# A change to a kernel

A Trainium2 kernel in raw Bass. Each change is traced through the code before it is run; then its result is given, and at the end why.

## The inputs

From the reference program:

~~~python
kernel_name = 'mk_gnn_resnorm_d4_gnn_r16_a645b5'
~~~

The reference program's inputs, by name, type and shape:

~~~text
x: float32 [3125, 64]
src: int32 [100000]
dst: int32 [100000]
edge_attr_4: float32 [100000, 4]
edge_type_9: int32 [100000]
node_vec: float32 [3125]
L0_gnn_Wq: float32 [64, 64]
L0_gnn_bq: float32 [64]
L0_gnn_Wk: float32 [64, 64]
L0_gnn_bk: float32 [64]
L0_gnn_Wv: float32 [64, 64]
L0_gnn_bv: float32 [64]
L0_gnn_Wo: float32 [64, 64]
L0_gnn_bo: float32 [64]
L0_gnn_Wf: float32 [64, 64]
L0_gnn_bf: float32 [64]
L0_gnn_gamma: float32 [64]
L0_gnn_beta: float32 [64]
L1_gnn_W: float32 [64, 64]
L1_gnn_We: float32 [3, 64]
L1_gnn_be: float32 [64]
L1_gnn_Wpre: float32 [192, 64]
L1_gnn_bpre: float32 [64]
L1_gnn_Wpost: float32 [832, 64]
L1_gnn_bpost: float32 [64]
L1_gnn_Wih: float32 [64, 192]
L1_gnn_bih: float32 [192]
L1_gnn_Whh: float32 [64, 192]
L1_gnn_bhh: float32 [192]
L2_gnn_W1a: float32 [64, 128]
L2_gnn_b1a: float32 [128]
L2_gnn_W1b: float32 [128, 128]
L2_gnn_b1b: float32 [128]
L2_gnn_W2a: float32 [128, 128]
L2_gnn_b2a: float32 [128]
L2_gnn_W2b: float32 [128, 128]
L2_gnn_b2b: float32 [128]
L2_gnn_Wlin: float32 [128, 64]
L2_gnn_blin: float32 [64]
L3_gnn_weights: float32 [3, 18, 64, 64]
L3_gnn_biases: float32 [3, 18, 64]
~~~

## The kernel

This version passes the check below. Parts that the changes do not touch are left out, as marked.

~~~python
from contextlib import ExitStack, nullcontext
import concourse.bass as bass
from concourse import mybir
F32 = mybir.dt.float32
BF16 = mybir.dt.bfloat16
I32 = mybir.dt.int32
I16 = mybir.dt.int16
U8 = mybir.dt.uint8
ALU = mybir.AluOpType
ACT = mybir.ActivationFunctionType
X_AXIS = mybir.AxisListType.X
P = 128
N, E, C, R = 3125, 100000, 64, 9
NB = 25
NP = NB * P
NV = N // NB
HEADS, HD = 4, 16
SLOTS = 16
REC = 6
EP, EW = 80, 1250
ROW = 125
NROW = E // ROW
NSTAGE = 2
# ... lines 24 to 31 stand in the diff
KV = 2 * C + 3
# ... lines 33 to 38 left out
def build(nc, a, out):
    dram = lambda name, shape, dt=F32: nc.dram_tensor(name, shape, dt, kind="Internal").ap()
# ... lines 41 to 43 left out
    sorted_dst = dram("sorted_dst", [E, 1], I32)
    sorted_rec = dram("sorted_rec", [E, REC], I32)
    tmin_tab = dram("tmin_tab", [NROW], I16)
# ... lines 47 to 52 stand in the diff
    x2_tab = dram("x2_tab", [NP, C])
    h1_tab = dram("h1_tab", [NP, 2 * C])
    cnt_tab = dram("cnt_tab", [NP, R])
    with ExitStack() as ctx:
        sb = lambda name, shape, dt=F32: ctx.enter_context(nc.sbuf_tensor(name, shape, dt))
        sem = lambda name: ctx.enter_context(nc.semaphore(name))
        arena = sb("arena", [P, 26600])
        def at(off, parts, *shape, dt=F32):
            n = 1
            for s in shape:
                n *= s
            v = arena[0:parts, off:off + n]
            if dt != F32:
                v = v.bitcast(dt)
            if len(shape) == 2:
                v = v.rearrange("p (a b) -> p a b", b=shape[1])
            if len(shape) == 3:
                v = v.rearrange("p (a b c) -> p a b c", b=shape[1], c=shape[2])
            return v
# ... lines 72 to 87 left out
        G = [at(0, P, SLOTS, KV), at(GBUF, P, SLOTS, KV)]
# ... lines 89 to 91 left out
        weighted = [at(6208, P, SLOTS, C + HEADS), at(21754, P, SLOTS, C + HEADS)]
        ownR = at(7296, P, NB, 3 * C)
        accV = at(12100, P, NB, C + HEADS)
# ... lines 95 to 102 stand in the diff
        accS = at(17300, P, NB, 2 * C)
# ... lines 104 to 123 left out
        T1 = sb("T1", [P, NP])
        T2 = sb("T2", [P, NP])
# ... lines 126 to 138 left out
        codes = sb("codes", [P, NB, 3])
        identB = sb("identB", [P, P], BF16)
# ... lines 141 to 153 left out
        oh_lo = sb("oh_lo", [ROW, 2, 4, P], BF16)
        oh_hi = sb("oh_hi", [ROW, 2, 4, NB * R], BF16)
# ... lines 156 to 162 stand in the diff
        slotI = sb("slotI", [P, SLOTS], I32)
# ... lines 164 to 172 left out
        reach = sb("reach", [P, BINS + 1])
# ... lines 174 to 178 left out
        smallI = sb("smallI", [P, 6, NB], I32)
        infoR = sb("infoR", [P, NB, 3], I32)
        bcast = sb("bcast", [NB, 2, P])
        cum = sb("cum", [P, 3, NB])
# ... lines 183 to 188 left out
        totI = sb("totI", [P, 3], I32)
        totF = sb("totF", [P, 2])
        nv = sb("nv", [P, NB])
        lsum = sb("lsum", [P, 2])
        ones = sb("ones", [P, P])
# ... lines 194 to 214 left out
        tp = ctx.enter_context(nc.psum_tensor("tp", [P, 2, 512], F32))
        mm = ctx.enter_context(nc.psum_tensor("mm", [P, 2, 512], F32))
        l3 = ctx.enter_context(nc.psum_tensor("l3", [P, 3, 512], F32))
        hist = ctx.enter_context(nc.psum_tensor("hist", [P, 512], F32))
# ... lines 219 to 221 left out
        w_in = sem("w_in")
# ... lines 223 to 258 stand in the diff
        attrsT_full, attrsT_ready, edge_terms = (sem(n) for n in ("attrsT_full", "attrsT_ready", "edge_terms"))
        lin_ready, lin_out = sem("lin_ready"), [sem(f"lin_out{u}") for u in range(2)]
        index_in, index_used = [sem(f"index_in{u}") for u in range(2)], sem("index_used")
        attrs_in = [sem(f"attrs_in{u}") for u in range(2)]
        h_ready, sq_ready, sums_full, hmax_ready, hmin_ready, sums_used = (
            sem(n) for n in ("h_ready", "sq_ready", "sums_full", "hmax_ready", "hmin_ready", "sums_used"))
# ... lines 265 to 296 left out
        recC = at(20330, EP, REC, dt=I32)
        unsorted = sb("unsorted", [P, 1], I32)
# ... lines 299 to 310 stand in the diff
        SI = lambda k: smallI[:, k, :]
# ... lines 312 to 316 left out
        def _(sp):
            dma = sp.dma_start
            row = lambda v: v.rearrange("(a n) -> a n", a=1)
            dma(dst_sb, a["dst"].rearrange("(p n) -> p n", p=EP)).then_inc(edges_in, 16)
            dst_rows = a["dst"].rearrange("(p n) -> p n", p=EP)
            dma(dst_next[0:EP - 1], dst_rows[1:, 0:1], allow_slow_non_contiguous=True).then_inc(edges_in, 16)
            dma(dst_next[EP - 1:], dst_rows[EP - 1:, EW - 1:]).then_inc(edges_in, 16)
# ... lines 324 to 331 left out
            with sp.If(flag > 0):
# ... lines 333 to 340 left out
                dma(rec_sb, sorted_rec.rearrange("(p n) c -> p n c", p=EP)).then_inc(resorted, 16)
            sp.wait_ge(dst_final, 1)
            dma(dst_tab.rearrange("(p n) -> p n", p=EP), dst_sb).then_inc(dst_out, 16)
            sp.wait_ge(tmin_cast, 1)
            dma(tmin_tab.rearrange("(p n) -> p n", p=EP), tmin_small).then_inc(tmin_out, 16)
            sp.wait_ge(tmin_out, 16)
            dma(tminB, row(tmin_tab).to_broadcast([P, NROW])).then_inc(tmin_in, 16)
            sp.wait_ge(rec_built, 1)
            dma(rec_tab[0:E, :].rearrange("(p n) c -> p n c", p=EP), rec_sb).then_inc(rec_out, 16)
            dma(rec_tab[E:, :].rearrange("(a n) c -> a (n c)", a=1), zrow[:].bitcast(I32)).then_inc(rec_out, 16)
            kv_rows = kv_tab.rearrange("(p b) c -> p b c", b=NB)
            for k, pair in enumerate(PAIRS):
# ... lines 353 to 364 stand in the diff
            sp.wait_ge(info_out, 16 * NB)
            own_rows = own_tab.rearrange("(p b) c -> p b c", b=NB)
            dma(infoR[:].bitcast(F32), own_rows[:, :, 3 * C:]).then_inc(info_in, 16)
# ... lines 368 to 374 stand in the diff
                dma(b_rows[:, pair[0]:pair[-1] + 1], sR[:, pair[0]:pair[-1] + 1]).then_inc(b_out, 16)
            def lin_rows(i, u):
                return lin_tab[u][bass.ds(i, 1)].rearrange("a p n -> (a p) n")
            def load_index(i, u):
                dma(lin[u][:, 0], lin_rows(i, u)[:, 0:SLOTS]).then_inc(index_in[u], 16)
            def load_attrs(i, u):
                dma(lin[u][:, 1:].rearrange("p k s -> p (k s)"), lin_rows(i, u)[:, SLOTS:]).then_inc(attrs_in[u], 16)
            pairs = sp.value_load(totI[0:1, 0:1], min_val=HI + 1, max_val=STEPS // 2 - 8)
            for u in range(2):
                sp.wait_ge(lin_out[u], 16 * (pairs + 1))
# ... lines 385 to 401 stand in the diff
                    if s >= 5:
                        sp.wait_ge(conv_full, s - 4)
                    dma(atL[s % 5], at_tab[s % NB]).then_inc(at_in[s % 5], 16)
        @block.gpsimd
        def _(pool):
# ... lines 407 to 455 left out
            for b in range(NB):
                pool.wait_ge(row_index, b // 5 + 1)
                gather(dstrow[:, b], dst_rows, SI(0)[:, b:b + 1]).then_inc(row_in[b // 5], 16)
# ... lines 459 to 461 left out
            pool.affine_select(out=Wslots[:], in_=Wslots[:], compare_op=ALU.is_ge, fill=0.0, base=0,
                               pattern=[[-3, SLOTS], [0, C]], channel_multiplier=1)
# ... lines 464 to 470 stand in the diff
                pool.wait_ge(stage_out[k], 16 * len(PAIRS[k::NSTAGE]))
            pool.wait_ge(rec_out, 32)
            def gather_loop(L, buf, table):
                pairs = pool.value_load(totI[0:1, 0:1], min_val=HI + 1, max_val=STEPS // 2 - 8)
# ... lines 475 to 494 left out
            pool.wait_ge(steps_in, 16)
            pool.wait_ge(codes_out, 16)
            gather_loop(LOOP0, G, kv_tab)
            pool.wait_ge(b_out, 16 * len(PAIRS))
            pairs = pool.value_load(totI[0:1, 0:1], min_val=HI + 1, max_val=STEPS // 2 - 8)
            with pool.Fori(0, pairs) as i:
                for u in range(2):
# ... lines 502 to 505 left out
                    pool.sem_inc(pool_steps, 1)
# ... lines 507 to 513 stand in the diff
                    scatter(x2_tab, infoR[:, b, 0:1], xN[:, b]).then_inc(x2_out, 16)
# ... lines 515 to 531 left out
        def _(pe):
# ... lines 533 to 561 left out
            with pe.If(flag > 0):
                with pe.Fori(0, EW) as i:
                    pe.wait_ge(column_ready, i + 1)
                    pe.matmul(l3[:, 2, 0:P], colF.to_broadcast([P, P]), ident[:], start=True, stop=True).then_inc(
# ... lines 566 to 575 left out
            pe.wait_ge(we_spread, 1)
# ... lines 577 to 611 stand in the diff
            pe.wait_ge(steps_in, 16)
# ... lines 613 to 615 left out
            pe.drain().then_inc(weighted_sums, 1)
            pe.drain().then_inc(at_full, 1)
            pairs = pe.value_load(totI[0:1, 0:1], min_val=HI + 1, max_val=STEPS // 2 - 8)
            with pe.Fori(0, pairs) as i:
                for u in range(2):
# ... lines 621 to 624 left out
                    with pe.If(new > 0):
                        pe.wait_ge(a_copied, finished(word))
# ... lines 627 to 631 left out
                    for s in range(SLOTS):
                        last = pe.matmul(wsum[u], ident[:], weighted[u][:, s], start=(s == 0), stop=(s == SLOTS - 1))
                    last.then_inc(weighted_sums, 1)
                    with pe.If(new > 0):
                        transpose_counts(finished(word))
            pe.wait_ge(ohA_ready, 2 * pairs + 1)
# ... lines 638 to 650 stand in the diff
            pe.wait_ge(mm_evac, ring["mm"])
# ... lines 652 to 654 left out
            def step1(i, u, with_hist):
                pe.wait_ge(attrs_in[u], 16 * (i + 1))
                pe.matmul(tp[0:3 * SLOTS, u, 0:P], eam[u].rearrange("p s k -> p (s k)"), ident[:],
                          start=True, stop=True).then_inc(attrsT_full, 1)
                pe.wait_ge(attrsT_ready, 2 * i + u + 1)
                pe.wait_ge(h_ready, 2 * i + u + 1)
                for j in range(2):
                    last = pe.matmul(mm[:, j, :], eaT[u], Wslots[:, 8 * j:8 * j + 8].rearrange("p s c -> p (s c)"),
                                     start=True, stop=True)
                last.then_inc(edge_terms, 1)
                for q in range(4 if with_hist else 0):
                    pe.wait_ge(hist_oh, 8 * i + 4 * u + q + 2)
                    for j in range(4):
                        last = pe.matmul(hist[:, 0:NB * R], oh_lo[:, q % 2, j], oh_hi[:, q % 2, j],
                                         start=False, stop=True, skip_group_check=True)
                    last.then_inc(hist_mm, 1)
                pe.wait_ge(sq_ready, 2 * i + u + 1)
                pe.wait_ge(sums_used, 2 * i + u + 1)
                for s in range(SLOTS):
                    last = pe.matmul(l3[:, u, 0:2 * C + R], ident[:], hh[u][:, s], start=(s == 0), stop=(s == SLOTS - 1))
                last.then_inc(sums_full, 1)
            pe.wait_ge(mm_evac, ring["mm"])
# ... lines 677 to 679 left out
            pe.matmul(l3[:, 1, 0:2 * C + R], zerosb[:, 0:P], zerosb[:, 0:2 * C + R], start=True, stop=True).then_inc(
                sums_full, 1)
            pairs = pe.value_load(totI[0:1, 0:1], min_val=HI + 1, max_val=STEPS // 2 - 8)
            with pe.Fori(0, HI) as i:
                for u in range(2):
                    step1(i, u, True)
# ... lines 686 to 692 stand in the diff
            pe.wait_ge(tp_evac, ring["tp"])
            for g in GROUPS:
# ... lines 695 to 701 stand in the diff
                for j, b in enumerate(pair):
# ... lines 703 to 708 left out
            def mlp(Wa, Wb, src, rows):
# ... lines 710 to 716 left out
                pe.wait_ge(mm_evac, ring["mm"])
            def conv(c, parts):
                pe.wait_ge(mm_evac, ring["mm"])
                pe.wait_ge(parts_ready, c + 1)
                w = parts.shape[2] * parts.shape[3]
                with pe.Fori(0, 5) as i:
                    for k in range(5):
                        pe.wait_ge(at_in[k], 16 * (i + 5 * c + 1))
                        pe.wait_ge(conv_evac, 5 * i + (k + 25 * c + 1))
                        for t in range(NB):
                            last = pe.matmul(conv_banks[k][:, 0:w], atL[k][:, cols(t)],
# ... lines 728 to 734 stand in the diff
            pe.wait_ge(z_done, 1)
# ... lines 736 to 740 left out
# ... lines 741 to 747 stand in the diff
                    pe.wait_ge(l3_used, b - 1)
                    pe.wait_ge(l3_usedA, b - 1)
                for j in range(3):
                    last = pe.matmul(rel_banks[b % 2][j][:, 0:6 * C], T1[0:C + 1, cols(b)],
                                     Wrel[:, 6 * j:6 * j + 6].rearrange("k r n -> k (r n)"), start=True, stop=True)
                last.then_inc(l3_full, 1)
        @block.scalar
        def _(act):
# ... lines 756 to 803 left out
            copy_all(T1, C)
# ... lines 805 to 822 stand in the diff
            pairs = act.value_load(totI[0:1, 0:1], min_val=HI + 1, max_val=STEPS // 2 - 8)
            with act.Fori(0, pairs) as i:
                for u in range(2):
# ... lines 826 to 837 left out
                    for j in range(0, 4, 2):
# ... lines 839 to 841 left out
                        for k in range(2):
                            last = act.activation(onehotA[:, j + k], distance[k], ACT.Relu,
# ... lines 844 to 847 left out
                    last.then_inc(ohA_ready, 1)
                    with act.If(new > 0):
                        copy_tiles(finished(word))
            act.wait_ge(ohA_summed, 2 * pairs + 1)
# ... lines 852 to 859 left out
# ... lines 860 to 867 stand in the diff
                        act.activation(rel_off[:, r], relation[u], ACT.Abs, bias=negrel[:, r:r + 1])
                    act.drain()
# ... lines 870 to 873 left out
                    for dst, bias, ready in ((hmax[u], neg[u], hmax_ready), (hmin[u], pos[u], hmin_ready)):
# ... lines 875 to 880 stand in the diff
# ... lines 881 to 917 left out
        def _(dve):
# ... lines 919 to 1036 left out
            for pair in PAIRS:
# ... lines 1038 to 1043 left out
                bank = mm[:, k % 2].rearrange("p (b c) -> p b c", c=4 * C)[:, 0:n]
# ... lines 1045 to 1048 left out
            dve.wait_ge(mm_full, ring["mm"] + 1)
            dve.tensor_copy(edgeB[:].rearrange("p a c -> p (a c)"), mm[:, ring["mm"] % 2, 0:4 * C])
            dve.tensor_copy(Wslots[:], bm(mm[0:3 * SLOTS, ring["mm"] % 2, 5 * C:6 * C], SLOTS)).then_inc(w_spread, 1)
            ts(lsum[:, 1:2], mm[:, ring["mm"] % 2, 4 * C:4 * C + 1], 1.0 / N, None, op0=ALU.mult).then_inc(mm_evac, 1)
# ... lines 1053 to 1055 left out
            for g in range(0, NB, 5):
                dve.wait_ge(row_in[g // 5], 16 * 5)
                tt(cmp_row[:, g:g + 5], dstrow[:, g:g + 5], bc(nodeF[:, g:g + 5], ROW), ALU.is_lt)
# ... lines 1059 to 1070 stand in the diff
            tt(S(END_), S(START_), S(DEG_), ALU.add)
            d()
            tt(at_least, bc(S(BIN_), BINS + 1), bm(binF[:], NB), ALU.is_ge)
            d()
# ... lines 1075 to 1081 stand in the diff
            tt(pairsN, pairsN, earlier, ALU.mult)
            infoN = ownN[:, :, 3 * C:].bitcast(I32)
            dve.tensor_copy(infoN[:, :, 0], nodeI[:])
            dve.tensor_copy(infoN[:, :, 1], S(START_))
# ... lines 1086 to 1092 stand in the diff
            d()
# ... lines 1094 to 1121 stand in the diff
            d()
            ts(SI(5)[0:NB, 0:1], S(MAXD_)[0:NB, 0:1], float(SLOTS - 1), None, op0=ALU.add)
# ... lines 1124 to 1126 left out
            dve.tensor_copy(S(NIT_)[0:NB, 0:1], SI(5)[0:NB, 1:2])
# ... lines 1128 to 1138 stand in the diff
            d()
            tt(slotOK[:], slotOK[:], bc(cum[:, 2], SLOTS), ALU.is_lt)
# ... lines 1141 to 1152 left out
            tt(fval[:, 1, 0:NB - 1], fval[:, 0, 1:NB], fval[:, 0, 0:NB - 1], ALU.subtract)
# ... lines 1154 to 1160 stand in the diff
            tt(ind3, bc(gF[:], NB), bm(cum[:, 0], SP_), ALU.is_ge)
            ts(totI[:, 0:1], totI[:, 1:2], 1, None, op0=ALU.logical_shift_right)
# ... lines 1163 to 1179 left out
            ts(tabF[:, 1], tabF[:, 1], 0.0, float(SLOTS), op0=ALU.max, op1=ALU.min)
# ... lines 1181 to 1187 stand in the diff
            dve.wait_ge(hist_in, 32)
# ... lines 1189 to 1339 left out
            zp = small[:, ZP_:ZP_ + 4, :].rearrange("p a b -> p (a b)").rearrange("p (b h) -> p b h", h=HEADS)
            ts(zp, accV[:, :, C:], 1.0, None, op0=ALU.add)
            d()
# ... lines 1343 to 1349 stand in the diff
            for g in GROUPS:
# ... lines 1351 to 1362 left out
            d()
# ... lines 1364 to 1370 stand in the diff
            for pair in PAIRS:
                k = ring["mm"]
# ... lines 1373 to 1376 left out
                dve.tensor_copy(sR[:, s], v[:, :, C:2 * C]).then_inc(ab_done, 1)
# ... lines 1378 to 1384 left out
            dve.memset(hmin[1], BIG)
# ... lines 1386 to 1391 stand in the diff
                blk = block_in(before)
                row_of = lambda acc: acc[:, bass.ds(blk, 1), :]
# ... lines 1394 to 1397 left out
                tt(v_, v_, l3[:, u:u + 1, 2 * C:2 * C + R], ALU.add).then_inc(sums_used, 1)
                dve.wait_ge(hmax_ready, g + 1)
                red_(red[:, 0:C], hmax[u].rearrange("p s c -> p c s"), X_AXIS, ALU.max)
                dve.wait_ge(hmin_ready, g + 1)
# ... lines 1402 to 1407 left out
            def step1(i, u, with_hist):
                blk = block_in(word[u])
                h = hh[u][:, :, 0:C]
                wait_rows(LOOP1, u)
                tt(h, G1[u], aR[:, bass.ds(blk, 1), :].to_broadcast([P, SLOTS, C]), ALU.add).then_inc(index_used, 1)
                dve.wait_ge(attrs_in[u], 16 * (i + 1))
                prepare_step(2 * i + u + 1, 1 - u)
                d().then_inc(LOOP1.free, 1)
                tt(h, h, bc(ewm[u], C), ALU.mult)
                d()
                dve.wait_ge(edge_terms, 2 * i + u + 1)
                tt(h, h, mm[:].rearrange("p a (s c) -> p (a s) c", c=C), ALU.add).then_inc(h_ready, 1)
                for q in range(4 if with_hist else 0):
                    dve.wait_ge(hist_mm, 8 * i + 4 * u + q + 1)
                    for j in range(4):
                        t = bass.ds(16 * (2 * i + u) + 4 * q + j, 1)
# ... lines 1424 to 1429 stand in the diff
                for u in range(2):
                    step1(i, u, True)
            with dve.Fori(HI, pairs) as i:
                for u in range(2):
# ... lines 1434 to 1439 stand in the diff
            ts(S(LOGD_), S(DEGR_), 1.0, None, op0=ALU.max)
# ... lines 1441 to 1455 left out
                tt(agg[:, :, dst], src, bm(rowsB[:, 2], NB), ALU.add)
# ... lines 1457 to 1463 stand in the diff
                s = slice(g[0], g[-1] + 1)
                v = mm[:, k % 2].rearrange("p (b c) -> p b c", c=2 * C)[:, 0:len(g)]
                tt(mpR[:, s], mpR[:, s], v[:, :, 0:C], ALU.add)
                tt(sR[:, s], v[:, :, C:2 * C], bc(S(RATIO_)[:, s], C), ALU.mult).then_inc(mm_evac, 1)
# ... lines 1468 to 1474 stand in the diff
            ask(d())
# ... lines 1476 to 1488 left out
            d()
# ... lines 1490 to 1496 stand in the diff
                dve.memset(acc, 0.0)
                begin_loop(L)
                pairs = dve.value_load(totI[0:1, 0:1], min_val=HI + 1, max_val=STEPS // 2 - 8)
# ... lines 1500 to 1555 left out
            tt(sR, sR, bm(rowsB[:, 3], NB), ALU.add)
# ... lines 1557 to 1563 stand in the diff
            cnts = cntR.rearrange("p b a r -> p b (a r)")
            red_(S(CNTT_), cnts, X_AXIS, ALU.add)
# ... lines 1566 to 1569 left out
            for lo, hi, b in ((lo, hi, b) for lo, hi in PARTS for b in range(lo, hi)):
                dve.wait_ge(l3_full, b + 1)
                for j in range(2):
                    last = tt(prodL3[b % 2][:, 6 * C * j:6 * C * (j + 1)].rearrange("p (r c) -> p r c", c=C),
# ... lines 1574 to 1609 left out
~~~

## The check

Each version is built for the chip and then run in the instruction-level simulator with its race detector on. The run must end, and the outputs must be finite and agree with the reference within bounds. A version can fail by a data race, a semaphore race, a deadlock, NaN or inf, wrong values, a read of memory that it has not written, or a refusal by the build. The simulator fills memory that was never written with NaN and refuses most reads of bytes that still belong to an earlier tile.

## Change 1, to the kernel above

~~~diff
--- before.py
+++ after.py
@@ -24,8 +24,8 @@
 STEPS = 6400
 SP_ = STEPS // P
 HI = 25
-GT = 9
-GW = GT * P
+GW = 512
+DIGITS = (0, 3, 8, 11, 16, 19, 22)
 BINS = 64
 BIG = 1.0e30
 EPS = 1e-5
@@ -47,6 +47,7 @@
     step_tab = dram("step_tab", [STEPS], I16)
     kv_tab = dram("kv_tab", [NP, KV])
     at_tab = dram("at_tab", [NB, P, NP], BF16)
+    at_pack = dram("at_pack", [NB, P, GW], I32)
     own_tab = dram("own_tab", [NP, OWN])
     b_tab = dram("b_tab", [NP, C])
     lin_tab = [dram(f"lin_tab{u}", [STEPS // 2, P, LREC]) for u in range(2)]
@@ -95,8 +96,9 @@
         onehotA = at(19450, P, 4 * GW // 2, dt=BF16).rearrange("p (s c) -> p s c", s=4)
         onehot = at(13800, P, 4 * GW, dt=BF16).rearrange("p (r s c) -> p r s c", r=2, s=4)
         colI = at(18408, P, GW // 2, dt=I16)
-        atS = at(23450, P, NP // 2, dt=BF16)
-        packed = at(25050, P, GW, dt=I32)
+        atS = at(23450, P, GW, dt=I32)
+        packed = at(25050, P, GW)
+        place = at(26190, P, NB, len(DIGITS))
         hsrc = at(19450, ROW, NROW, dt=I32)
         accMx = at(14100, P, NB, C)
         accMn = at(15700, P, NB, C)
@@ -156,7 +158,8 @@
         part = sb("hist_part", [ROW, NROW])[:]
         code = sb("hist_code", [ROW, NROW])[:]
         htyp = at(22650, ROW, NROW, dt=I32)
-        zerosb = sb("zerosb", [P, GW // 3], BF16)
+        zerosb = sb("zerosb", [P, GW], BF16)
+        edge_sums = sb("edge_sums", [P, 3, NB])
         ident = sb("ident", [P, P])
         nodeI = sb("nodeI", [P, NB], I32)
         nodeF = sb("nodeF", [P, NB])
@@ -223,36 +226,38 @@
         tmin_cast, tmin_out, tmin_in = sem("tmin_cast"), sem("tmin_out"), sem("tmin_in")
         rec_built, rec_out = sem("rec_built"), sem("rec_out")
         row_index, row_in = sem("row_index"), [sem(f"row_in{k}") for k in range(5)]
-        start_done, ends_shifted = sem("start_done"), sem("ends_shifted")
-        bins_ready, bins_summed, rank_done = sem("bins_ready"), sem("bins_summed"), sem("rank_done")
+        plan_done, STARTS, BINNED, RANKS, CODES, MAXIMA, ROUNDS, WORDS = sem("plan_done"), 1, 2, 3, 4, 5, 6, 7
+        plan_sums, ENDS, BINS_OVER, MAXIMA_T, ROUNDS_OVER = sem("plan_sums"), 1, 2, 3, 4
         info_out, info_in = sem("info_out"), sem("info_in")
-        deg_done, degT_full, nit_done, cum_full = sem("deg_done"), sem("degT_full"), sem("nit_done"), sem("cum_full")
-        steps_done, steps_out, steps_in = sem("steps_done"), sem("steps_out"), sem("steps_in")
+        steps_out, steps_in = sem("steps_out"), sem("steps_in")
         tp_full, tp_evac = sem("tp_full"), sem("tp_evac")
         mm_full, mm_evac = sem("mm_full"), sem("mm_evac")
         act_q, act_r = sem("act_q"), sem("act_r")
         stage_out = [sem(f"stage_out{k}") for k in range(NSTAGE)]
         stage_ready, we_spread = sem("stage_ready"), sem("we_spread")
         own_in = sem("own_in")
-        x1_done, x2_done, wv_done, ab_done, agg_done, out_done = (
-            sem(n) for n in ("x1_done", "x2_done", "wv_done", "ab_done", "agg_done", "out_done"))
+        x_done, X1, X2, X3 = sem("x_done"), 1, 2, 3
+        sums_done, WV, AGG, OUT = sem("sums_done"), 1, 2, 3
+        ab_done = sem("ab_done")
         b_out, x2_out, h1_out = sem("b_out"), sem("x2_out"), sem("h1_out")
         z_done = sem("z_done")
         edge_full = sem("edge_full")
         hist_in, hist_oh, hist_mm, hist_done, hist_out = (
             sem(n) for n in ("hist_in", "hist_oh", "hist_mm", "hist_done", "hist_out"))
         cnt_in = sem("cnt_in")
-        x3_done, l3_full, l3_used, final_done, final_out = (
-            sem(n) for n in ("x3_done", "l3_full", "l3_used", "final_done", "final_out"))
+        l3_full, l3_used, final_done, final_out = (sem(n) for n in ("l3_full", "l3_used", "final_done", "final_out"))
         ones_back = sem("ones_back")
         l3_usedA, counts_ready, prod_summed = sem("l3_usedA"), sem("counts_ready"), sem("prod_summed")
         pool_steps = sem("pool_steps")
-        codes_done, codes_out = sem("codes_done"), sem("codes_out")
+        codes_out = sem("codes_out")
         col_ready = sem("col_ready")
         oh_ready, oh_summed = sem("oh_ready"), sem("oh_summed")
         ohA_operands, ohA_ready, ohA_summed = sem("ohA_operands"), sem("ohA_ready"), sem("ohA_summed")
         weighted_ready, weighted_sums = sem("weighted_ready"), sem("weighted_sums")
-        a_copied, a_bytes = sem("a_copied"), sem("a_bytes")
+        a_copied = sem("a_copied")
+        pack_in, pack_split, pack_cast, at_stored = (
+            sem(n) for n in ("pack_in", "pack_split", "pack_cast", "at_stored"))
+        edges_counted, edges_known = sem("edges_counted"), sem("edges_known")
         at_full, at_ready, at_out = sem("at_full"), sem("at_ready"), sem("at_out")
         at_in = [sem(f"at_in{k}") for k in range(5)]
         parts_ready, conv_full, conv_evac = sem("parts_ready"), sem("conv_full"), sem("conv_evac")
@@ -299,12 +304,17 @@
         hsrc_q = at(20250, ROW, NROW, dt=I32)
         WMAX = 64 * (NB - 1) + 32 + SLOTS
         finished = lambda word: nc.s_assert_within(word >> 6, 1, NB - 1)
-        at_banks = [tp[:, 0], tp[:, 1], mm[:, 0], mm[:, 1]]
         rel_banks = [[l3[:, 0], l3[:, 1], l3[:, 2]], [mm[:, 0], mm[:, 1], hist[:]]]
         conv_banks = [l3[:, 0], l3[:, 1], l3[:, 2], hist[:], mm[:, 1]]
         distance = [T1[:, GW * k:GW * (k + 1)] for k in range(2)]
         wsum = [hist[:, 0:C + HEADS], hist[:, 256:256 + C + HEADS]]
-        a_blk = T2[:, 0:3 * GW // 2].bitcast(BF16).rearrange("p (k c) -> p k c", k=3)
+        a_un = T1[:, 0:NP // 2].bitcast(BF16)
+        a_un3 = a_un[:, 0:6 * GW].rearrange("p (k h c) -> p h k c", h=2, c=GW)
+        pack_sb = T1[:, NP // 2:NP // 2 + GW].bitcast(I32)
+        even_sb = T1[:, NP // 2 + GW:NP // 2 + 2 * GW].bitcast(I32)
+        odd_sb = T1[:, NP // 2 + 2 * GW:NP // 2 + 3 * GW].bitcast(I32)
+        top_sb = at(12640, P, P, dt=I32)
+        digits_of = lambda t: t.bitcast(U8).rearrange("p (c k) -> p k c", k=4)
         (K_, CNT_, START_, END_, DEG_, BIN_, BLKMAX_, RANK_, PER_, RB_, DEGR_, PTR_, REM_, MAXD_, NIT_, ZP_,
          SAFE_, HAS_, RATIO_, MU_, VAR_, STD_, LOGD_, CNTT_) = range(24)
         S = lambda k: small[:, k, :]
@@ -353,12 +363,12 @@
                 s, b = k % NSTAGE, slice(pair[0], pair[-1] + 1)
                 sp.wait_ge(stage_ready, k + 1)
                 dma(kv_rows[:, b, 0:2 * C], stage[:, s, 0:len(pair)]).then_inc(stage_out[s], 16)
-            sp.wait_ge(rank_done, 1)
+            sp.wait_ge(plan_done, RANKS)
             dma(hsrc, a["src"].rearrange("(p n) -> p n", p=ROW)).then_inc(hist_in, 16)
             dma(htyp, a["edge_type_9"].rearrange("(p n) -> p n", p=ROW)).then_inc(hist_in, 16)
-            sp.wait_ge(codes_done, 1)
+            sp.wait_ge(plan_done, CODES)
             dma(kv_rows[:, :, 2 * C:], codes[:]).then_inc(codes_out, 16)
-            sp.wait_ge(steps_done, 1)
+            sp.wait_ge(plan_done, WORDS)
             dma(step_tab.rearrange("(p n) -> p n", p=P), tabI[:]).then_inc(steps_out, 16)
             sp.wait_ge(steps_out, 16)
             dma(stepW[:], row(step_tab)).then_inc(steps_in, 16)
@@ -368,7 +378,7 @@
             dma(ownR, own_rows[:, :, 0:3 * C]).then_inc(own_in, 16)
             for b in range(NB):
                 sp.wait_ge(at_ready, b + 2)
-                dma(at_tab[b], atS).then_inc(at_out, 16)
+                dma(at_pack[b], atS).then_inc(at_out, 16)
             b_rows = b_tab.rearrange("(p b) c -> p b c", b=NB)
             for k, pair in enumerate(PAIRS):
                 sp.wait_ge(ab_done, k + 1)
@@ -385,17 +395,25 @@
             for u in range(2):
                 load_index(0, u)
                 load_attrs(0, u)
-            with sp.Fori(0, pairs - 1) as i:
+            sp.wait_ge(at_out, 16 * (NB + 1))
+            def load_step(i, u):
+                sp.wait_ge(index_used, 2 * i + u + 1)
+                load_index(i + 1, u)
+                sp.wait_ge(hmin_ready, 2 * i + u + 2)
+                load_attrs(i + 1, u)
+            with sp.Fori(0, HI) as i:
+                sp.wait_ge(pack_split, i + 1)
+                dma(pack_sb, at_pack[bass.ds(i, 1)].rearrange("a p n -> (a p) n")).then_inc(pack_in, 16)
                 for u in range(2):
-                    sp.wait_ge(index_used, 2 * i + u + 1)
-                    load_index(i + 1, u)
-                    sp.wait_ge(hmin_ready, 2 * i + u + 2)
-                    load_attrs(i + 1, u)
+                    load_step(i, u)
+            with sp.Fori(HI, pairs - 1) as i:
+                for u in range(2):
+                    load_step(i, u)
             sp.wait_ge(hist_done, 1)
             dma(cnt_tab.rearrange("(p b) c -> p b c", b=NB),
                 histo[:].rearrange("p (b c) -> p b c", c=R)).then_inc(hist_out, 16)
-            sp.wait_ge(at_out, 16 * (NB + 1))
-            sp.wait_ge(x2_done, 1)
+            sp.wait_ge(at_stored, 16 * (NB + 1))
+            sp.wait_ge(x_done, X2)
             big = sp.value_load(totI[0:1, 2:3], min_val=0, max_val=1)
             with sp.If(big < 1):
                 for s in range(2 * NB):
@@ -464,7 +482,7 @@
             pool.drain()
             pool.affine_select(out=Wslots[:], in_=Wslots[:], compare_op=ALU.is_ge, fill=0.0, base=2,
                                pattern=[[3, SLOTS], [0, C]], channel_multiplier=-1).then_inc(w_diag, 1)
-            pool.wait_ge(rank_done, 1)
+            pool.wait_ge(plan_done, RANKS)
             for b in range(NB):
                 scatter(own_tab, SI(3)[:, b:b + 1], ownN[:, b]).then_inc(info_out, 16)
             for k in range(NSTAGE):
@@ -507,7 +525,7 @@
                     for s in range(SLOTS):
                         with (pool.If(left >= s + 1) if s else nullcontext()):
                             gather(G1[u][:, s], b_tab, row_of[u][:, s:s + 1]).then_inc(LOOP1.rows_landed[u], 16)
-            pool.wait_ge(x2_done, 1)
+            pool.wait_ge(x_done, X2)
             big = pool.value_load(totI[0:1, 2:3], min_val=0, max_val=1)
             with pool.If(big > 0):
                 for b in range(NB):
@@ -577,35 +595,30 @@
             product_group([(P, (C * j, C * (j + 1)), [(WeB[:, j], Wedge[:])]) for j in range(4)]
                           + [(P, (4 * C, 4 * C + 1), [(ones[0:NV, :], lsum[0:NV, 0:1])]),
                              (3 * SLOTS, (5 * C, 6 * C), [(WeR[:].rearrange("p s k -> p (s k)"), Wedge[:])])])
-            pe.wait_ge(start_done, 1)
+            pe.wait_ge(plan_done, STARTS)
             pe.matmul(l3[0:P - 1, 1, 0:1], ident[:, 1:P], S(START_)[:, 0:1], start=True, stop=True).then_inc(
-                ends_shifted, 1)
-            pe.wait_ge(bins_ready, 1)
+                plan_sums, 1)
+            pe.wait_ge(plan_done, BINNED)
             pe.matmul(l3[:, 2, 0:BINS], triU[:], own_bin[:], start=True, stop=False)
-            pe.matmul(l3[:, 2, 0:BINS], ones[:], reach[:, 1:], start=False, stop=True).then_inc(bins_summed, 1)
-            pe.wait_ge(deg_done, 1)
-            pe.transpose(l3[0:NB, 0, 0:P], S(BLKMAX_), ident[:]).then_inc(degT_full, 1)
-            pe.wait_ge(nit_done, 1)
+            pe.matmul(l3[:, 2, 0:BINS], ones[:], reach[:, 1:], start=False, stop=True).then_inc(plan_sums, 1)
+            pe.wait_ge(plan_done, MAXIMA)
+            pe.transpose(l3[0:NB, 0, 0:P], S(BLKMAX_), ident[:]).then_inc(plan_sums, 1)
+            pe.wait_ge(plan_done, ROUNDS)
             pe.matmul(l3[:, 1, 0:NB], bcast[:, 0], triI[:], start=True, stop=True)
             pe.matmul(l3[:, 1, NB:2 * NB], bcast[:, 0], triE[:], start=True, stop=True)
             pe.matmul(l3[:, 1, 2 * NB:3 * NB], bcast[:, 1], ident[0:NB, 0:NB], start=True, stop=True).then_inc(
-                cum_full, 1)
+                plan_sums, 1)
             def clear_counts():
-                for j in range(3):
-                    pe.matmul(l3[:, j, 0:GW // 3], zerosb[:, 0:P], zerosb[:], start=True, stop=True)
+                pe.matmul(l3[:, 0, :], zerosb[:, 0:P], zerosb[:], start=True, stop=True)
             def count_slots(hot):
                 for j in range(4):
-                    for b3 in range(3):
-                        last = pe.matmul(l3[:, b3, 0:GW // 3], identB[:], hot[:, j, b3 * (GW // 3):(b3 + 1) * (GW // 3)],
-                                         start=False, stop=True, skip_group_check=True)
+                    last = pe.matmul(l3[:, 0, :], identB[:], hot[:, j], start=False, stop=True, skip_group_check=True)
                 return last
             def transpose_counts(done):
                 pe.wait_ge(at_ready, done)
-                pe.wait_ge(a_bytes, done)
-                for t in range(NB):
-                    bank = at_banks[t // 8].bitcast(BF16)
-                    k, c = divmod(t, GT)
-                    last = pe.transpose(bank[:, (t % 8) * P:(t % 8 + 1) * P], a_blk[:, k, c * P:(c + 1) * P], identB[:])
+                pe.wait_ge(a_copied, done)
+                for c in range(GW // P):
+                    last = pe.transpose(tp[:, 0, c * P:(c + 1) * P], packed[:, c * P:(c + 1) * P], ident[:])
                 last.then_inc(at_full, 1)
             pe.wait_ge(tp_evac, ring["tp"])
             pe.wait_ge(mm_evac, ring["mm"])
@@ -638,13 +651,13 @@
             count_slots(onehotA).then_inc(ohA_summed, 1)
             transpose_counts(NB)
             pe.wait_ge(at_ready, NB + 1)
-            pe.wait_ge(wv_done, 1)
+            pe.wait_ge(sums_done, WV)
             transpose_all(lambda b: sR[:, b])
             pe.wait_ge(ones_back, 1)
             for g in GROUPS:
                 product_group([(P, (C * j, C * (j + 1)), [(T1[0:C + 1, cols(b)], Wo[:])])
                                for j, b in enumerate(g)])
-            pe.wait_ge(x1_done, 1)
+            pe.wait_ge(x_done, X1)
             transpose_all(lambda b: x1R[:, b])
             for g in GROUPS:
                 product_group([(C, (0, P * len(g)), [(W1[:], T2[0:C, g[0] * P:(g[-1] + 1) * P])])])
@@ -686,7 +699,9 @@
             with pe.Fori(HI, pairs) as i:
                 for u in range(2):
                     step1(i, u, False)
-            pe.wait_ge(agg_done, 1)
+            pe.wait_ge(edges_counted, 1)
+            pe.matmul(l3[:, 2, 0:1], ones[:], totF[:, 0:1], start=True, stop=True).then_inc(edges_known, 1)
+            pe.wait_ge(sums_done, AGG)
             for h in range(2):
                 for g in GROUPS:
                     transpose_group([agg[:, b, 2 * h:2 * h + 2].rearrange("p a c -> p (a c)") for b in g])
@@ -695,7 +710,7 @@
                 product_group([(P, (P * j, P * (j + 1)),
                                 [(aggT[h][:, cols(b)], Wagg[:, h].rearrange("p a c -> p (a c)")) for h in range(2)])
                                for j, b in enumerate(g)])
-            pe.wait_ge(out_done, 1)
+            pe.wait_ge(sums_done, OUT)
             transpose_all(lambda b: sR[:, b])
             for pair in PAIRS:
                 parts = []
@@ -728,7 +743,7 @@
                                              parts[:, t].rearrange("p k c -> p (k c)"),
                                              start=(t == 0), stop=(t == NB - 1))
                         last.then_inc(conv_full, 1)
-            pe.wait_ge(x2_done, 1)
+            pe.wait_ge(x_done, X2)
             big = pe.value_load(totI[0:1, 2:3], min_val=0, max_val=1)
             with pe.If(big < 1):
                 conv(0, parts2)
@@ -741,7 +756,7 @@
             mlp(W2a, W2b, lambda b: h1R[:, b], P)
             for g in GROUPS:
                 product_group([(P, (C * j, C * (j + 1)), [(hT[:, cols(b)], Wlin[:])]) for j, b in enumerate(g)])
-            pe.wait_ge(x3_done, 1)
+            pe.wait_ge(x_done, X3)
             transpose_all(lambda b: x1R[:, b])
             for b in range(NB):
                 if b >= 2:
@@ -805,18 +820,12 @@
             act.wait_ge(x_in, 32)
             act.activation(nv[:], nv[:], ACT.Ln, bias=ones[:, 0:1], accum_out=lsum[:, 0:1]).then_inc(edge_full, 1)
             def copy_counts(done):
-                act.activation(packed.rearrange("p (a c) -> p a c", a=3), l3[:, :, 0:GW // 3], ACT.Copy)
-                act.drain().then_inc(a_copied, 1)
                 act.wait_ge(at_full, done)
-                act.activation(a_blk, packed.bitcast(U8).rearrange("p (c k) -> p k c", k=4)[:, 0:3],
-                               ACT.Copy).then_inc(a_bytes, 1)
+                act.activation(packed, l3[:, 0, :], ACT.Copy).then_inc(a_copied, 1)
             def copy_tiles(done):
                 act.wait_ge(at_out, 16 * done)
                 act.wait_ge(at_full, done + 1)
-                for j, bank in enumerate(at_banks):
-                    n = min(8 * P, NP - 8 * P * j)
-                    last = act.activation(atS[:, 8 * P * j:8 * P * j + n], bank[:, 0:n // 2].bitcast(BF16), ACT.Copy)
-                last.then_inc(at_ready, 1)
+                act.activation(atS, tp[:, 0, :], ACT.Copy).then_inc(at_ready, 1)
             act.wait_ge(steps_in, 16)
             act.drain().then_inc(at_ready, 1)
             act.drain().then_inc(at_out, 16)
@@ -860,8 +869,17 @@
             std()
             copy_all(T2, C)
             pairs = act.value_load(totI[0:1, 0:1], min_val=HI + 1, max_val=STEPS // 2 - 8)
-            with act.Fori(0, pairs) as i:
-                for u in range(2):
+            def unpack(i):
+                act.wait_ge(pack_split, i + 2)
+                act.wait_ge(at_stored, 16 * (i + 1))
+                sums = lambda k: edge_sums[:, k, bass.ds(i, 1)]
+                act.activation(a_un3[:, 0], digits_of(even_sb)[:, 0:3], ACT.Copy, accum_out=sums(0))
+                act.activation(a_un3[:, 1], digits_of(odd_sb)[:, 0:3], ACT.Copy, accum_out=sums(1))
+                act.activation(a_un[:, 6 * GW:], digits_of(top_sb)[:, 0], ACT.Copy, accum_out=sums(2))
+                act.drain().then_inc(pack_cast, 1)
+                act.dma_start(at_tab[bass.ds(i, 1)].rearrange("a p n -> (a p) n"), a_un).then_inc(at_stored, 16)
+            def step1(i, u, with_unpack):
+                if True:
                     act.wait_ge(attrsT_full, 2 * i + u + 1)
                     act.activation(eaT[u], tp[0:3 * SLOTS, u, 0:P], ACT.Copy).then_inc(attrsT_ready, 1)
                     for r in range(R):
@@ -875,6 +893,15 @@
                         for s in range(SLOTS):
                             last = act.activation(dst[:, s], hh[u][:, s, 0:C], ACT.Identity, bias=bias[:, s:s + 1])
                         last.then_inc(ready, 1)
+                if with_unpack:
+                    unpack(i)
+            with act.Fori(0, HI) as i:
+                for u in range(2):
+                    step1(i, u, u == 0)
+            with act.Fori(HI, pairs) as i:
+                for u in range(2):
+                    step1(i, u, False)
+            act.wait_ge(at_stored, 16 * (NB + 1))
             asked()
             act.activation(S(LOGD_), S(LOGD_), ACT.Ln, bias=ones[:, 0:1]).then_inc(act_r, 1)
             asked()
@@ -1059,12 +1086,12 @@
                 d()
                 red_(S(CNT_)[:, g:g + 5], cmp_row[:, g:g + 5], X_AXIS, ALU.add)
             d()
-            stt(out=S(START_), in0=S(K_), scalar=float(ROW), in1=S(CNT_), op0=ALU.mult, op1=ALU.add).then_inc(start_done, 1)
+            stt(out=S(START_), in0=S(K_), scalar=float(ROW), in1=S(CNT_), op0=ALU.mult, op1=ALU.add).then_inc(plan_done, 1)
             dve.memset(S(DEG_), 0.0)
             tt(earlier, bc(binF[:, 0:NB], NB), bm(binF[:, 0:NB], NB), ALU.is_gt)
             d()
             tt(S(DEG_)[:, 0:NB - 1], S(START_)[:, 1:], S(START_)[:, 0:NB - 1], ALU.subtract)
-            dve.wait_ge(ends_shifted, 1)
+            dve.wait_ge(plan_sums, ENDS)
             tt(S(DEG_)[0:P - 1, NB - 1:], l3[0:P - 1, 1, 0:1], S(START_)[0:P - 1, NB - 1:], ALU.subtract)
             d()
             ts(S(BIN_), S(DEG_), float(BINS - 1), None, op0=ALU.min)
@@ -1075,7 +1102,7 @@
             red_(reach[:], at_least.rearrange("p b k -> p k b"), X_AXIS, ALU.add)
             d()
             tt(own_bin[:], reach[:, 0:BINS], reach[:, 1:], ALU.subtract)
-            d().then_inc(bins_ready, 1)
+            d().then_inc(plan_done, 1)
             tt(pairsN, bc(S(BIN_), NB), bm(S(BIN_), NB), ALU.is_equal)
             tt(binned, bc(S(BIN_), BINS), bm(binF[:, 0:BINS], NB), ALU.is_equal)
             d()
@@ -1086,7 +1113,7 @@
             dve.tensor_copy(infoN[:, :, 2], S(END_))
             d()
             red_(S(CNT_), pairsN, X_AXIS, ALU.add)
-            dve.wait_ge(bins_summed, 1)
+            dve.wait_ge(plan_sums, BINS_OVER)
             tt(binned, binned, bm(l3[:, 2, 0:BINS], NB), ALU.mult)
             d()
             red_(S(RANK_), binned, X_AXIS, ALU.add)
@@ -1094,28 +1121,31 @@
             tt(S(RANK_), S(RANK_), S(CNT_), ALU.add)
             d()
             dve.tensor_copy(SI(1), S(RANK_))
-            ts(S(PER_), S(RANK_), float(GW), None, op0=ALU.is_ge)
-            ts(S(RB_), S(RANK_), float(2 * GW), None, op0=ALU.is_ge)
-            d()
-            ts(S(ZP_), S(RB_), 65280.0, 1.0, op0=ALU.mult, op1=ALU.add)
-            tt(S(RB_), S(PER_), S(RB_), ALU.add)
-            d()
-            stt(out=codes[:, :, 0], in0=S(RB_), scalar=-float(GW), in1=S(RANK_), op0=ALU.mult, op1=ALU.add)
-            stt(out=codes[:, :, 1], in0=S(PER_), scalar=255.0, in1=S(ZP_), op0=ALU.mult, op1=ALU.add)
+            ts(SI(0), SI(1), GW - 1, None, op0=ALU.bitwise_and)
+            ts(SI(5), SI(1), 9, None, op0=ALU.logical_shift_right)
+            dve.memset(place[:, :, 0], 1.0)
+            d()
+            dve.tensor_copy(codes[:, :, 0], SI(0))
+            dve.tensor_copy(S(PER_), SI(5))
+            d()
+            for k in range(1, len(DIGITS)):
+                ts(place[:, :, k], S(PER_), float(k), float(2 ** DIGITS[k] - 2 ** DIGITS[k - 1]), op0=ALU.is_ge, op1=ALU.mult)
+            d()
+            red_(codes[:, :, 1], place, X_AXIS, ALU.add)
             ts(SI(2), SI(1), 7, None, op0=ALU.logical_shift_right)
             ts(SI(4), SI(1), 127, None, op0=ALU.bitwise_and)
             d()
-            stt(out=SI(3), in0=SI(4), scalar=float(NB), in1=SI(2), op0=ALU.mult, op1=ALU.add).then_inc(rank_done, 1)
+            stt(out=SI(3), in0=SI(4), scalar=float(NB), in1=SI(2), op0=ALU.mult, op1=ALU.add).then_inc(plan_done, 1)
             d()
             dve.tensor_copy(codes[:, :, 2], SI(3))
-            d().then_inc(codes_done, 1)
+            d().then_inc(plan_done, 1)
             tt(pairsN, bc(binF[:, 0:NB], NB), bm(SI(2), NB), ALU.is_equal)
             d()
             tt(pairsN, pairsN, bm(S(DEG_), NB), ALU.mult)
             d()
             red_(S(BLKMAX_), pairsN, X_AXIS, ALU.max)
-            d().then_inc(deg_done, 1)
-            dve.wait_ge(degT_full, 1)
+            d().then_inc(plan_done, 1)
+            dve.wait_ge(plan_sums, MAXIMA_T)
             red_(S(MAXD_)[0:NB, 0:1], l3[0:NB, 0, 0:P], X_AXIS, ALU.max)
             d()
             ts(S(MAXD_)[0:NB, 0:1], S(MAXD_)[0:NB, 0:1], 1.0, None, op0=ALU.max)
@@ -1128,11 +1158,10 @@
             d()
             dve.tensor_copy(bcast[:, 0], S(NIT_)[0:NB, 0:1].to_broadcast([NB, P]))
             dve.tensor_copy(bcast[:, 1], S(MAXD_)[0:NB, 0:1].to_broadcast([NB, P]))
-            d().then_inc(nit_done, 1)
-            dve.wait_ge(cum_full, 1)
+            d().then_inc(plan_done, 1)
+            dve.wait_ge(plan_sums, ROUNDS_OVER)
             dve.tensor_copy(cum[:].rearrange("p a b -> p (a b)"), l3[:, 1, 0:3 * NB])
             d()
-            red_(totF[:, 0:1], cum[:, 2], X_AXIS, ALU.max)
             tt(nitB[:], cum[:, 0], cum[:, 1], ALU.subtract)
             d()
             tt(slotOK[:], bm(slotF[:], NB), bc(nitB[:], SLOTS), ALU.mult)
@@ -1154,7 +1183,6 @@
             red_(tabF[:, 0], ind3, X_AXIS, ALU.add)
             d()
             tt(ind3, bc(gF[:], NB), bm(cum[:, 0], SP_), ALU.is_equal)
-            ts(totI[:, 2:3], totF[:, 0:1], 255.0, None, op0=ALU.is_gt)
             d()
             red_(tabF[:, 2], ind3[:, :, 0:NB - 1], X_AXIS, ALU.add)
             d()
@@ -1181,7 +1209,7 @@
             stt(out=tabF[:, 0], in0=tabF[:, 2], scalar=32.0, in1=tabF[:, 0], op0=ALU.mult, op1=ALU.add)
             d()
             tt(tabI[:], tabF[:, 0], tabF[:, 1], ALU.add)
-            d().then_inc(steps_done, 1)
+            d().then_inc(plan_done, 1)
             dve.wait_ge(rec_out, 32)
             for u in range(2):
                 dve.memset(G[u], 0.0)
@@ -1343,7 +1371,7 @@
             dve.reciprocal(zp, zp)
             d()
             tt(sR.rearrange("p b (h c) -> p b h c", h=HEADS), accV[:, :, 0:C].rearrange("p b (h c) -> p b h c", h=HEADS),
-               zp.unsqueeze(3).to_broadcast([P, NB, HEADS, HD]), ALU.mult).then_inc(wv_done, 1)
+               zp.unsqueeze(3).to_broadcast([P, NB, HEADS, HD]), ALU.mult).then_inc(sums_done, 1)
             dve.memset(T1[C:C + 1], 1.0)
             dve.memset(T2[C:C + 1], 1.0).then_inc(ones_back, 1)
             own = lambda k: ownR[:, :, k * C:(k + 1) * C]
@@ -1364,7 +1392,7 @@
             tt(x1R[:], x1R[:], own(2), ALU.add)
             d()
             layernorm(x1R[:], x1R[:])
-            d().then_inc(x1_done, 1)
+            d().then_inc(x_done, 1)
             for g in GROUPS:
                 n = P * len(g)
                 mm_take(lambda bank: dve.tensor_copy(T1[0:C, g[0] * P:g[0] * P + n], bank[0:C, 0:n]))
@@ -1386,6 +1414,9 @@
             d().then_inc(hmax_ready, 1)
             d().then_inc(hmin_ready, 1)
             d().then_inc(hist_mm, 2)
+            d().then_inc(pack_split, 1)
+            d().then_inc(pack_cast, 1)
+            d().then_inc(at_stored, 16)
             d().then_inc(h_ready, 1)
             d().then_inc(sums_used, 1)
             def add_step(g, u):
@@ -1424,6 +1455,13 @@
                         ts(oh_lo[:, q % 2, j], laneI[0:ROW], part[:, t], None, op0=ALU.is_equal)
                         last = ts(oh_hi[:, q % 2, j], codeI[0:ROW], code[:, t], None, op0=ALU.is_equal)
                     last.then_inc(hist_oh, 1)
+                if with_hist and u == 0:
+                    dve.wait_ge(pack_in, 16 * (i + 1))
+                    dve.wait_ge(pack_cast, i + 1)
+                    ts(even_sb, pack_sb, 0x070707, None, op0=ALU.bitwise_and)
+                    ts(odd_sb, pack_sb, 3, 0x071F1F, op0=ALU.logical_shift_right, op1=ALU.bitwise_and)
+                    ts(top_sb, pack_sb[:, 0:P], 22, 3, op0=ALU.logical_shift_right, op1=ALU.bitwise_and)
+                    d().then_inc(pack_split, 1)
                 add_step(2 * i + u, 1 - u)
                 end_step(u)
             with dve.Fori(0, HI) as i:
@@ -1434,6 +1472,9 @@
                     step1(i, u, False)
             d()
             add_step(2 * pairs, 1)
+            dve.wait_ge(pack_cast, NB + 1)
+            red_(totF[:, 0:1], edge_sums[:].rearrange("p k b -> p (k b)"), X_AXIS, ALU.add)
+            d().then_inc(edges_counted, 1)
             dve.wait_ge(hist_mm, 8 * HI + 2)
             dve.tensor_copy(histo[:], hist[:, 0:NB * R]).then_inc(hist_done, 1)
             ts(S(HAS_), S(DEGR_), 0.0, None, op0=ALU.is_gt)
@@ -1457,7 +1498,11 @@
             d()
             for dst in range(3):
                 tt(agg[:, :, dst], agg[:, :, dst], bc(S(HAS_), C), ALU.mult)
-            d().then_inc(agg_done, 1)
+            d().then_inc(sums_done, 1)
+            dve.wait_ge(edges_known, 1)
+            ts(totI[:, 2:3], l3[:, 2, 0:1], float(E), None, op0=ALU.is_lt)
+            dve.wait_ge(at_stored, 16 * (NB + 1))
+            dve.memset(T1[C:C + 1], 1.0)
             for g in GROUPS:
                 k = ring["mm"]
                 dve.wait_ge(mm_full, k + 1)
@@ -1468,7 +1513,7 @@
                 ring["mm"] += 1
             d()
             tt(sR, sR, mpR, ALU.add)
-            d().then_inc(out_done, 1)
+            d().then_inc(sums_done, 1)
             for pair in PAIRS:
                 n = len(pair)
                 mm_take(lambda bank: dve.tensor_copy(flat3(gates[:, pair[0]:pair[-1] + 1]), bank[:, 0:4 * C * n]))
@@ -1490,7 +1535,7 @@
             dve.tensor_copy(x1R[:], sR)
             d()
             layernorm(xN[:], x1R[:])
-            d().then_inc(x2_done, 1)
+            d().then_inc(x_done, 1)
             def sum_loop(L, buf, acc, w):
                 for u in range(2):
                     dve.memset(buf[u], 0.0)
@@ -1557,7 +1602,7 @@
             d()
             layernorm(x1R[:], sR)
             dve.memset(T1[C:C + 1], 1.0)
-            d().then_inc(x3_done, 1)
+            d().then_inc(x_done, 1)
             dve.wait_ge(cnt_in, 16 * NB)
             dve.tensor_copy(cntR[:, :, 1], accT[:])
             d()
~~~

### Trace

1. Hunks in order.
   - Constants: `GW` goes from 1152 to 512, `GT` is removed and `DIGITS` is added.
   - DRAM: `at_pack`, [25,128,512] I32.
   - Arena: `atS` and `packed` take 512 words each, and `place` sits at 26190.
   - SBUF: `zerosb` is 512 wide, and `edge_sums` is new.
   - Semaphores: chains are merged into `plan_done`, `plan_sums`, `x_done` and `sums_done`; `pack_in`, `pack_split`, `pack_cast`, `at_stored`, `edges_counted` and `edges_known` are new.
   - Views: `a_un`, `pack_sb`, `even_sb` and `odd_sb` in T1, `top_sb` at 12640.
   - SP: stores to `at_pack`, waits `at_out`, splits the loop and feeds `pack_sb`.
   - PE: counts in `l3` bank 0 only, makes four fp32 transposes into `tp` bank 0, and adds an edge-total matmul into `l3` bank 2.
   - ACT: shorter copies, plus `unpack` with its own DMA.
   - DVE: `codes` from digits, the split, the total, a new `totI[:, 2:3]` and a memset of T1 row C.

2. Merged semaphores. DVE raises `plan_done` in order: `START_` 1, `own_bin` 2, `SI(3)` 3, `codes` 4, `BLKMAX_` 5, `bcast` 6, `tabI` 7. The waits are STARTS, BINNED, RANKS, CODES, MAXIMA, ROUNDS, WORDS, the same seven. PE alone raises `plan_sums` four times, in the order DVE waits: ENDS, BINS_OVER, MAXIMA_T, ROUNDS_OVER. `x_done` counts x1, x2, x3, and `sums_done` counts WV, AGG, OUT, all from DVE. One engine increments each chain in order, so no other increment can meet a wait.

3. Digit codes. The highest rank is 3199, and 3199>>9 = 6, which gives seven digits. `place[:, :, 0]` is 1; for k up to the block, `2 ** DIGITS[k] - 2 ** DIGITS[k - 1]` is added, so the sum telescopes to 2^DIGITS[block]. Rank 700 gives column 188 and weight 8; rank 3199 gives column 127 and weight 2^22. Powers of two are exact in bf16. A `d()` lies between each producer and reader. `SI(0)` was the row-gather index, but DVE has waited `row_in[g // 5], 16 * 5` for all five groups, so those gathers are over.

4. Does `place` at 26190..26365 meet another live tenant? The arena ends at 26600, so it is in bounds. The old `packed` ran to 26202; `htyp` ends at 23450 and `weighted[1]` at 22842. Some views are left out, so nothing more can be said.

5. Counting. One bank holds 512 fp32. `clear_counts` writes all 512 columns with start=True, and the counts add with start=False. The printed shapes agree: `onehotA` is 1024 words = 4 x 512 bf16, `onehot` is 2048 words = 2 x 4 x 512, and `colI` is 256 words = 512 I16. The two `distance` slices fill T1[0:1024]. The weighted sum stays below 2^24 while the top digit is at most 3.

6. Pack handshake in loop 0. ACT's drains set `at_ready` = 1, `at_out` = 16, and PE's drain sets `at_full` = 1.
   - done = 1: ACT copies bank 0 to `packed`, making `a_copied` 1. PE transposes, making `at_full` 2. ACT sees `at_out` 16 and writes `atS`, making `at_ready` 2. SP's b = 0 waits for 2 and stores, reaching `at_out` 32.
   - done = 2: `copy_counts` needs `at_full` 2, so `packed` is no longer being read. `copy_tiles` needs `at_out` 32, so `atS` has left.
   - done = 25: `at_ready` is 26 and `at_out` is 416.

   SP's new `at_out, 16 * (NB + 1)` is 416, before any `at_pack` read. PE's next overwrite of `tp` bank 0 waits for `at_ready`, hence for ACT's read.

7. Layout after transposing. Partition = source within its tile, column 128c + destination, digit k = tile 4k + c. `a_un` therefore needs digit k at 512k. In `"p (k h c) -> p h k c"` with h = 2, slot (h, k) is digit 2k+h. Mask 0x070707 takes digits 0, 2, 4 at bits 0, 8, 16. A shift of 3 with 0x071F1F takes digits 1, 3, 5 with widths 5, 5, 3. A shift of 22 with 3 takes digit 6, and the 128 columns of `top_sb` fill `a_un[:, 3072:]`. The bytes then read as [P, 3, 512] against [P, 3, 512]. The two DVE operations are both bit operations, for which the Trainium skill's scalar-operand page gives raw-bit exactness.

8. Unpack loop, starting at `pack_split` 1, `pack_cast` 1, `at_stored` 16.
   - i = 0: SP passes 1 and fetches. DVE needs `pack_in` 16 and `pack_cast` 1, splits, and makes `pack_split` 2. ACT needs 2 and 16, casts, makes `pack_cast` 2 and stores, giving 32.
   - i = 12: SP 13, DVE 208 and 13, ACT 14 and 208.
   - i = 24: SP 25, DVE 400 and 25, ACT 26 and 400; the end values are `pack_cast` 26 and `at_stored` 416.

   The final waits ask for exactly 26 and 416. Only one store is in flight at a time, so partial completions cannot mix.

9. Can these waits form a cycle? DVE splitting at i needs ACT's cast of i-1, which needs the split of i-1. SP's fetch i comes after `hmin_ready` 2i+1, produced by ACT step 2i-1. ACT reaches that step after `unpack(i-1)`, whose split does not depend on fetch i. `unpack(i)` comes after ACT's own `hmin_ready`, so SP can continue. The printed waits have no cycle. SP's trips are 25 plus `pairs - 1 - 25`, the former total, where `pairs` is at least HI+2.

10. Does ACT's store read `a_un` before the casts land? `act.drain().then_inc(pack_cast, 1)` stands between the casts and `act.dma_start`; the PSUM page says a drain waits for the engine to go fully idle. The next cast waits `at_stored`, so the source is not overwritten.

11. T1 ownership. The first `pack_split` follows DVE's evacuation of the `ab` products, hence PE's reads of T1. The views end at word 3136 of 3200. The ones row is destroyed; DVE rebuilds `T1[C:C+1]` after `at_stored` 416 and before `sums_done` OUT. If `aggT[0]` were T1, that memset could run beside a copy into it; its definition is left out. `top_sb` lies in `accV`, which was consumed into `sR` earlier; any other loop-1 tenant of 12640..12768 is not printed.

12. Edge total. `edge_sums` columns 0..24 are all written, three rows each, before `pack_cast` reaches 26. DVE reduces to `totF` and drains; PE sums with `ones` into `l3` bank 2, while the loop sums used banks 0 and 1. DVE reads after `edges_known`. A carry turns 8 or 32 edges into 1, so overflow makes the total smaller than E and selects the gather path. All printed loads of `totI[0:1, 2:3]` follow X2.

13. No printed line gives a failure. The riskiest new access is the T1 reuse with its rebuilt ones row; `dve.wait_ge(at_stored, 16 * (NB + 1))` closes it against the last store. Hidden arena aliases leave some chance of a race. The forecast is a pass.

Verdict before the run: it passes the check (chance of passing: 75 in 100).

### Result

The version failed with a data race.

~~~text
RaceCondition: Single-core race (core 0)
READ(smallI) without proper synchronization with prior op WRITE(smallI) which is DVE instruction #124, but this READ is only synchronized with DVE instructions through #123.
Prior Instruction I-5221 : DVE TensorCopy out=[dt.int32@smallI_set+25:[[150, 128], [1, 25]]] in=[dt.float32@small_set+175:[[600, 128], [1, 25]]] 
Current Instruction I-5222 : DVE TensorScalarPtr out=[dt.int32@smallI_set:[[150, 128], [1, 25]]] in=[dt.int32@smallI_set+25:[[150, 128], [1, 25]], 511] op0=AluOpType.bitwise_and reverse0=False op1=AluOpType.bypass reverse1=False apply_transpose=False is_tensor_scalar_addr=False is_scalar_tensor_tensor=False is_tensor_tensor_scan=False negate_second_output=False 
~~~

## Trying a fix

The message pairs DVE instruction #124, `dve.tensor_copy(SI(1), S(RANK_))`, which writes `smallI` at offset 25, with the following `bitwise_and` by 511, which reads offset 25 and writes offset 0. That reader is synchronized only through #123. The change put `ts(SI(0), SI(1), GW - 1, ...)` and the shift into `SI(5)` directly behind the copy. The replaced lines there read `S(RANK_)`, already drained, and `SI(1)` was first read several drains later. Step 3 wrongly claims a `d()` between every producer and reader. Queue order does not make a read-after-write safe on VectorE. The repair supplies a `d()` after the copy and before both readers; one serves both. The later printed pairs, through `place`, `S(PER_)`, `codes` and `totF`, have their drains or waits.

~~~diff
--- before.py
+++ after.py
@@ -1122,4 +1122,5 @@
             d()
             dve.tensor_copy(SI(1), S(RANK_))
+            d()
             ts(SI(0), SI(1), GW - 1, None, op0=ALU.bitwise_and)
             ts(SI(5), SI(1), 9, None, op0=ALU.logical_shift_right)
~~~

The added drain completes the write of `SI(1)` before the mask and the shift read it. It increments no semaphore, so `plan_done` keeps its seven counts, and it takes no space. The remaining risk lies behind this early stop: the run never reached the pack handshake, the reuse of T1 or the edge total, and unprinted tenants of `place`, `top_sb` or `aggT` could still clash. The printed waits there hold, so a pass is more likely. Chance of passing: 75 in 100.

The patched version passed the check.

The run confirms that the added `d()` removes the race and that the later phases pass the simulator's check; the patched version was not run on a chip. It cures the fault with one drain and gives up no part of the change. The definition of `d()` is left out; its use as `d().then_inc(...)` and the run fit the reading that it is a DVE drain. In the try's cause, `SI(1)` "was first read several drains later" is loose: the removed lines show exactly two `d()` lines in between.

## Why change 1 failed

The rule that decides the case is that program order on DVE does not make a read-after-write safe; the message applies it, and the Trainium skill's VectorE page states it. Before the change, two `d()` lines stood between the copy and its first reader, `ts(SI(2), SI(1), 7, ...)`.

A chip would be at risk too: that page reports stale reads measured on trn2 between consecutive dependent DVE operations. An `SI(0)` computed from stale bytes of `SI(1)` would put wrong columns in `codes`. The page also found one intervening operation enough, so the `SI(5)` read is less exposed there.

The trace in hindsight. Step 3 went wrong: "A `d()` lies between each producer and reader." The `SI(1)` copy is a context line of the hunk, and in the failing version the first `d()` after it came only behind `ts(SI(0), SI(1), ...)`, `ts(SI(5), SI(1), ...)` and `dve.memset(place[:, :, 0], 1.0)`. The printed hunk was enough to see this before the run, so step 13's "No printed line gives a failure" was false as well.

The digit arithmetic of step 3 recounts correctly. Step 12 is incomplete: a carry turns 8 or 32 edges into 1 for digits 0 to 4, and for digit 5 in the first 128 columns (in the others its carry into bit 22 is not read, so 8 edges become 0), but the top digit is kept with mask 3, so its overflow drops 4 edges. The total still falls below `E`, so that step's conclusion stands. Step 11's doubt about T1 was never a proven fault; the patched version keeps those lines and passes.

To carry over. When an edit makes VectorE instructions read a different buffer, find the last write of that buffer and check that something orders it before the first new read: for a write by VectorE a drain or a wait that covers it, for a write by another engine or a DMA a wait that covers it. Do so also when the write is an unchanged context line.
